# A change to a kernel

A Trainium2 kernel in raw Bass for eight cores. Each change is traced through the code before it is run; then its result is given, and at the end why.

## The inputs

From the reference program:

~~~python
kernel_name = 'mk_prb_d1_jaxref_2048_5a4065'
def setup_inputs(seed: int = 0):
    np.random.seed(seed)
    _w = jnp.asarray
    def _L0_attn_setup():
        import jax, jax.numpy as jnp
        import numpy as np
        NUM_HEADS = 16
        LN_EPS = 1e-05
        def _rope(x):
            S, D = (x.shape[-2], x.shape[-1])
            rot = D // 2
            inv_freq = 1.0 / 10000.0 ** (jnp.arange(0, rot, 2, dtype=jnp.float32) / rot)
            ang = jnp.arange(S, dtype=jnp.float32)[:, None] * inv_freq[None, :]
            ang = jnp.repeat(ang, 2, axis=-1)
            cos, sin = (jnp.cos(ang), jnp.sin(ang))
            xr, xp = (x[..., :rot], x[..., rot:])
            x1, x2 = (xr[..., 0::2], xr[..., 1::2])
            rot_half = jnp.stack((-x2, x1), axis=-1).reshape(xr.shape)
            xr = xr * cos + rot_half * sin
            return jnp.concatenate([xr, xp], axis=-1)
        key = jax.random.key(seed)
        k1, k2, k3 = jax.random.split(key, 3)
        B, S, D = (4, 2048, 2048)
        X = jax.random.normal(k1, (B, S, D), dtype=jnp.float32)
        ln_w = jnp.ones((D,), dtype=jnp.float32)
        ln_b = jnp.zeros((D,), dtype=jnp.float32)
        W_in = jax.random.normal(k2, (D, 3 * D), dtype=jnp.float32) * 0.02
        W_out = jax.random.normal(k3, (D, D), dtype=jnp.float32) * 0.02
        return {'X': X, 'ln_w': ln_w, 'ln_b': ln_b, 'W_in': W_in, 'W_out': W_out}
    _L0_attn_in = _L0_attn_setup()
    def _L0_ffn_setup():
        import jax, jax.numpy as jnp
        import numpy as np
        ZERO_POINT = 128.0
        def _dequant(wq, scale):
            return (wq.astype(jnp.float32) - ZERO_POINT) * scale[:, None]
        key = jax.random.key(seed)
        ks = jax.random.split(key, 7)
        H, I = (2048, 8192)
        B, S = (2, 2048)
        hidden_state = jax.random.normal(ks[0], (B, S, H), dtype=jnp.float32)
        gate_w = jax.random.randint(ks[1], (I, H), 0, 256, dtype=jnp.int32)
        up_w = jax.random.randint(ks[2], (I, H), 0, 256, dtype=jnp.int32)
        down_w = jax.random.randint(ks[3], (H, I), 0, 256, dtype=jnp.int32)
        gate_scale = jax.random.uniform(ks[4], (I,), dtype=jnp.float32) * 0.02
        up_scale = jax.random.uniform(ks[5], (I,), dtype=jnp.float32) * 0.02
        down_scale = jax.random.uniform(ks[6], (H,), dtype=jnp.float32) * 0.02
        return {'hidden_state': hidden_state, 'gate_w': gate_w, 'gate_scale': gate_scale, 'up_w': up_w, 'up_scale': up_scale, 'down_w': down_w, 'down_scale': down_scale}
    _L0_ffn_in = _L0_ffn_setup()
    _d = {
        "L0_attn_X": _L0_attn_in["X"],
        "L0_attn_ln_w": _L0_attn_in["ln_w"],
        "L0_attn_ln_b": _L0_attn_in["ln_b"],
        "L0_attn_W_in": _L0_attn_in["W_in"],
        "L0_attn_W_out": _L0_attn_in["W_out"],
        "L0_ffn_gate_w": _L0_ffn_in["gate_w"],
        "L0_ffn_gate_scale": _L0_ffn_in["gate_scale"],
        "L0_ffn_up_w": _L0_ffn_in["up_w"],
        "L0_ffn_up_scale": _L0_ffn_in["up_scale"],
        "L0_ffn_down_w": _L0_ffn_in["down_w"],
        "L0_ffn_down_scale": _L0_ffn_in["down_scale"],
    }
    _x0 = _d["L0_attn_X"]
    _d["L0_attn_X"] = jax.random.normal(jax.random.fold_in(jax.random.key(seed), 1), (4, 2048, 2048), dtype=_x0.dtype)
    del _x0
    return _d
~~~

## The kernel

This version passes the check below. Parts that the changes do not touch are left out, as marked.

~~~python
import math
from contextlib import ExitStack
import numpy as np
import ml_dtypes
import concourse.bass as bass
import concourse.mybir as mybir
from concourse.bass_utils import run_bass_kernel_spmd
F32 = mybir.dt.float32
BF16 = mybir.dt.bfloat16
AF = mybir.ActivationFunctionType
ALU = mybir.AluOpType
AX = mybir.AxisListType
BF = ml_dtypes.bfloat16
B, S, D, NH, DH, II = 4, 2048, 2048, 16, 128, 8192
ND = D // 128
NT = S // 128
NTO = 8
NI = II // 128
SCALE = 1.0 / math.sqrt(DH)
EPS = 1e-5
INV_D = 1.0 / D
def tiles_of(p):
    if p:
        return ([(k + x, t) for k, n in (("Q", 2), ("K", 4)) for t in range(n) for x in "RP"]
                + [("V", t) for t in range(16)])
    out = []
    for t in range(4):
        if t < 2:
            out += [("QR", t), ("QP", t)]
        out += [("KR", t), ("KP", t)] + [("V", 4 * t + i) for i in range(4)]
    return out
TILES = [tiles_of(p) for p in range(8)]
PLACE = [{t: i for i, t in enumerate(ts)} for ts in TILES]
TURNS = [[t for t in ts if t[0][1:] == "R"] for ts in TILES]
SQUARES = [("Q", 0, 0), ("Q", 1, 0), ("K", 0, 0), ("K", 1, 0), ("K", 0, 1), ("K", 1, 1)]
SQUARE_STEP = [20, 29, 39, 43, 47, 52]
NORM_STEP = [25, 28, 31, 35, 41, 42, 45, 46, 50, 51, 55, 58]
NORM_TURN = [False] * 4 + [True, False] * 3 + [True, True]
DEN_STEP = [5] * 7 + [7]
def plan_of(p):
    work = []
    for i, (kind, t) in enumerate(TILES[p]):
        work += [(0.5 if kind == "V" else 1.0, ("mm", i, c)) for c in range(ND)]
        if kind[1:] == "P":
# ... lines 45 to 52 left out
PLAN = [None] + [plan_of(p) for p in range(1, 8)]
EARLY = [0, 1, 2, 4, 5, 7]
FILL = [[] for _ in range(64)]
for _i in range(len(EARLY) * 14):
    FILL[24 + _i * 40 // (len(EARLY) * 14)].append((_i // 14, _i % 14))
LATE = [8, 9] + EARLY + [3, 6] + list(range(10, 32))
BATCHES = [[0], [1], [2], [3], [4, 5, 6, 7], [8, 9, 10, 11], [12, 13, 14, 15]]
class Program:
    def __init__(self, nc, st):
        self.nc = nc
        d = {}
        def din(name, shape, dtype):
            d[name] = nc.dram_tensor(name, shape, dtype, kind="ExternalInput").ap()
        din("xb", [S, D], F32)
        din("wip", [24, 128, 4096], F32)
        din("wop", [4, 128, 8192], F32)
        din("gbp", [32, 128, 4096], BF16)
        din("ubp", [32, 128, 4096], BF16)
# ... lines 71 to 80 left out
        d["out"] = nc.dram_tensor("out", [NTO * 128, D], F32, kind="ExternalOutput").ap()
        d["xns"] = nc.dram_tensor("xns", [128, ND, 1024], BF16, kind="Internal").ap()
        d["ctxs"] = nc.dram_tensor("ctxs", [NH, 128, 1024], BF16, kind="Internal").ap()
        self.d = d
        def at(name, shape, dtype, offset):
            return nc.alloc_sbuf_tensor_at(name, shape, dtype, offset=offset)
# ... lines 87 to 113 left out
        self.qm = at("qm", [128, 2], F32, c + 5632)
        self.km = at("km", [128, 2], F32, c + 5664)
        self.biasc = [at(f"biasc{i}", [128, 2], F32, c + 5696 + 32 * i) for i in range(2)]
        a = 22272
        self.xn2 = [at(f"xn2_{k}", [128, ND * 512], BF16, a + 16384 * k) for k in range(4)]
        self.cos = at("cos_sb", [128, S], F32, 87808)
        self.sin = at("sin_sb", [128, S], F32, 96000)
        self.k2 = [at(f"k2_{i}", [128, 2 * S], BF16, 104192 + 8192 * i) for i in range(2)]
        self.q2 = [at(f"q2_{i}", [128, 2 * 1024], BF16, 120576 + 4096 * i) for i in range(2)]
        self.v2 = [at(f"v2_{i}", [128, NT * 256], BF16, 128768 + 8192 * i) for i in range(2)]
        self.wbf = [at(f"wbf{i}", [128, 4096], BF16, 145152 + 8192 * i) for i in range(3)]
        self.wf32 = [at(f"wf32_{i}", [128, 512], F32, 169728 + 2048 * i) for i in range(4)]
        self.ebig = at("ebig", [128, 16 * 512], BF16, 177920)
        self.tsum = at("tsum", [128, 2048], F32, 194304)
        self.es = [at(f"es{i}", [128, 512], F32, 202496 + 2048 * i) for i in range(2)]
        self.rb = at("rb", [128, 512], F32, 206592)
        self.rraw = [at(f"rraw{i}", [128, 512], BF16, 208640 + 1024 * i) for i in range(2)]
        self.ra = [at(f"ra{i}", [128, 512], F32, 210688 + 2048 * i) for i in range(2)]
        self.rs = at("rs", [128, 512], F32, 214784)
        self.sqb = at("sqb", [128, 1024], BF16, 216832)
        self.ctx = [at(f"ctx{i}", [128, 2 * 1024], BF16, 218880 + 4096 * i) for i in range(2)]
        xt_at = [a + 32768, a + 40960, a + 49152, a + 57344, 177920, 186112, 194304, 112384,
                 a + 49152, a + 57344, 177920, 186112, 194304, 112384, 136960, 218880]
        self.xt = [at(f"xt{t}", [128, D], F32, o) for t, o in enumerate(xt_at)]
        self.xnst = [at("xnst0", [128, 8, 512], BF16, 136960), at("xnst1", [128, 8, 512], BF16, 218880)]
        self.bt = [at(f"bt{i}", [128, 128], F32, 202496 + 512 * i) for i in range(4)]
        self.ri = at("ri", [128, 512], F32, 206592)
        self.ctxf = at("ctxf", [128, NH * 1024], BF16, a)
        self.wob = [at(f"wob{i}", [128, 8192], BF16, a + 32768 + 16384 * i) for i in range(2)]
        self.wof = [[at(f"wof{w}{i}", [128, 512], F32, o + 2048 * i) for i in range(4)]
                    for w, o in enumerate((208640, 218880))]
        self.acc = at("out_acc", [128, NTO * D], F32, 87808)
        self.hfm = at("hfm", [128, NI * 512], BF16, a)
        self.xnfm = at("xnfm", [128, ND * 1024], BF16, 153344)
        self.wstage = at("wstage", [128, 16384], BF16, 186112)
        self.sgp = at("sgp", [128, 512], F32, 218880)
        self.sup = at("sup", [128, 512], F32, 220928)
        self.dsc = [at(f"dsc{i}", [128, 512], F32, 222976 + 2048 * i) for i in range(2)]
        ws = self.wstage
        self.gb2 = [ws[:, p * 4096:(p + 1) * 4096] for p in range(2)]
        self.ub2 = [ws[:, 8192 + p * 4096:8192 + (p + 1) * 4096] for p in range(2)]
        self.dw2 = [ws[:, q * 8192:(q + 1) * 8192] for q in range(2)]
        self.bank = [nc.alloc_psum_tensor(f"bank{i}", [128, 512], F32) for i in range(8)]
# ... lines 157 to 166 left out
        sem = lambda name: st.enter_context(nc.semaphore(name))
# ... lines 168 to 176 left out
        self.s_r2 = sem("s_r2")
        self.s_sc = sem("s_sc")
        self.s_xha = sem("s_xha")
        self.s_xhp = sem("s_xhp")
        self.s_bt = sem("s_bt")
        self.s_bT = sem("s_bT")
        self.s_ri = sem("s_ri")
        self.s_tr = sem("s_tr")
        self.s_te = sem("s_te")
        self.s_tn = sem("s_tn")
        self.s_xd = [sem(f"s_xd{i}") for i in range(2)]
        self.s_wl = [sem(f"s_wl{i}") for i in range(4)]
        self.s_wc = sem("s_wc")
        self.s_pj = sem("s_pj")
        self.s_ev = sem("s_ev")
        self.s_tu = sem("s_tu")
        self.s_ta = sem("s_ta")
        self.s_ts = sem("s_ts")
        self.s_ro = sem("s_ro")
        self.s_sq = sem("s_sq")
        self.s_nm = sem("s_nm")
        self.s_nr = sem("s_nr")
        self.s_bi = sem("s_bi")
        self.s_ms = sem("s_ms")
        self.s_ex = sem("s_ex")
        self.s_av = sem("s_av")
        self.s_sm = sem("s_sm")
        self.s_es = sem("s_es")
        self.s_dn = sem("s_dn")
        self.s_rc = sem("s_rc")
        self.s_cx = sem("s_cx")
        self.s_cd = [sem(f"s_cd{i}") for i in range(2)]
        self.s_cl = sem("s_cl")
        self.s_wol = [sem(f"s_wol{i}") for i in range(4)]
        self.s_woc = sem("s_woc")
        self.s_po = sem("s_po")
        self.s_poe = sem("s_poe")
        self.s_pf = sem("s_pf")
        self.s_pp = sem("s_pp")
        self.s_poa = sem("s_poa")
        self.s_xl = sem("s_xl")
        self.s_ds = [sem(f"s_ds{i}") for i in range(2)]
        self.s_r1p = sem("s_r1p")
        self.s_lg = [sem(f"s_lg{i}") for i in range(2)]
        self.s_lu = [sem(f"s_lu{i}") for i in range(2)]
        self.s_ld = [sem(f"s_ld{i}") for i in range(2)]
# ... lines 223 to 239 left out
    def evicted(self, p, tile):
        return 28 * p + PLACE[p][tile] + 1
    def turned(self, p, tile):
        return 6 * p + TURNS[p].index(tile) + 1
    def sync(self, e):
        d = self.d
        self.load_x(e, 0)
        for i, (name, dst) in enumerate([("lnwc", self.lnw), ("lnbc", self.lnb), ("idf", self.idf)]):
            e.dma_start(out=dst[:, :], in_=d[name][:, :]).then_inc(self.s_const[i], 16)
        for t in (1, 2, 3):
            self.load_x(e, t)
        self.load_w(e, 0)
        for i, (name, dst) in enumerate([("pmat", self.pm), ("cosp", self.cos), ("sinp", self.sin)]):
            e.dma_start(out=dst[:, :], in_=d[name][:, :]).then_inc(self.s_const[3 + i], 16)
        self.load_w(e, 1)
        for t in (4, 5, 6, 7):
            self.load_x(e, t)
        self.load_w(e, 2)
        e.wait_ge(self.s_tr, 16)
        for t in (8, 9):
            self.load_x(e, t)
        self.spill_x(e, 0)
        e.wait_ge(self.s_tr, 32)
        for t in (10, 11, 12, 13):
            self.load_x(e, t)
        self.spill_x(e, 1)
        e.wait_ge(self.s_xd[0], 32)
        self.load_x(e, 14)
        e.wait_ge(self.s_xd[1], 32)
        self.load_x(e, 15)
        self.load_w(e, 3)
        self.load_w(e, 4)
        for i, (name, dst) in enumerate([("gscp", self.gsc), ("uscp", self.usc)]):
            e.dma_start(out=dst[:, :], in_=d[name][:, :]).then_inc(self.s_const[6 + i], 16)
        for g in range(7):
            self.load_w(e, 3 * (g + 1) + 2)
            if g:
                self.spill_ctx(e, 2 * g - 1)
            if g < 6:
                self.load_w(e, 3 * (g + 2))
            self.spill_ctx(e, 2 * g)
            if g < 6:
                self.load_w(e, 3 * (g + 2) + 1)
        e.wait_ge(self.s_ro, 6 * 8)
        e.wait_ge(self.s_pj, 28 * 8)
        for n in range(8):
            self.load_wo(e, n)
        for q in range(2):
            e.wait_ge(self.s_cd[q], 16 * 6)
        for h in range(12):
            self.load_ctx(e, h)
        self.spill_ctx(e, 13)
        for n in range(8, 16):
            self.load_wo(e, n)
        for q in range(2):
            e.wait_ge(self.s_cd[q], 16 * 7)
            self.load_ctx(e, 12 + q)
        for n in range(16, 32):
            self.load_wo(e, n)
        e.wait_ge(self.s_cx, 32)
        for q in range(2):
            e.dma_start(out=self.xnfm[:, q * 8192:(q + 1) * 8192], in_=d["xns"][:, 8 * q:8 * q + 8, :]
                        ).then_inc(self.s_xl, 16)
        for n in range(32, 48):
            self.load_wo(e, n)
        for i in range(2):
            self.load_gu(e, 0, i)
        for n in range(48, 64):
            self.load_wo(e, n)
        e.wait_ge(self.s_woc, 64)
        for tg in range(2):
            for fg in range(2):
                if tg:
                    e.wait_ge(self.s_tv, 12 + 4 * fg)
                self.load_ds(e, tg, fg)
            for i in range(32):
                if tg or i >= 2:
                    self.load_gu(e, tg, i)
            for m in range(16):
                par = m % 2
                if m < 2:
                    e.wait_ge(self.s_u, tg * 64 + 64)
                else:
                    e.wait_ge(self.s_dp, tg * 16 + m - 1)
                e.dma_start(out=self.dw2[par], in_=d["dwp"][m, :, :]).then_inc(self.s_ld[par], 16)
                if m in (7, 11):
                    fg = m // 4 + 1
                    e.wait_ge(self.s_tv, tg * 16 + 4 * (fg - 1))
                    self.load_ds(e, tg, fg)
        e.wait_ge(self.s_st, 16 * 32)
    def load_x(self, e, t):
        e.dma_start(out=self.xt[t][:, :], in_=self.d["xb"][t * 128:(t + 1) * 128, :]).then_inc(self.s_ldx[t], 16)
    def load_w(self, e, j):
        for q in range(8):
            n = 8 * j + q
            if n >= 4:
                e.wait_ge(self.s_wc, n - 3)
            e.dma_start(out=self.wf32[n % 4][:, :], in_=self.d["wip"][j, :, q * 512:(q + 1) * 512]
                        ).then_inc(self.s_wl[n % 4], 16)
    def spill_x(self, e, k):
        for q in range(2):
            e.wait_ge(self.s_tn, 16 * k + 8 * q + 8)
            e.dma_start(out=self.d["xns"][:, 8 * q:8 * q + 8, k * 512:(k + 1) * 512], in_=self.xnst[q][:, :, :]
                        ).then_inc(self.s_xd[q], 16)
    def spill_ctx(self, e, h):
        e.wait_ge(self.s_cx, 2 * h + 2)
        e.dma_start(out=self.d["ctxs"][h, :, :], in_=self.ctx[h // 2 % 2][:, (h % 2) * 1024:(h % 2 + 1) * 1024]
                    ).then_inc(self.s_cd[h % 2], 16)
    def load_ctx(self, e, h):
        e.dma_start(out=self.ctxf[:, h * 1024:(h + 1) * 1024], in_=self.d["ctxs"][h, :, :]).then_inc(self.s_cl, 16)
    def load_wo(self, e, n):
        if n >= 4:
            e.wait_ge(self.s_woc, n - 3)
        e.dma_start(out=self.wof[n >= 16][n % 4][:, :], in_=self.d["wop"][n // 16, :, (n % 16) * 512:(n % 16 + 1) * 512]
                    ).then_inc(self.s_wol[n % 4], 16)
    def load_gu(self, e, tg, i):
        n, par = tg * 32 + i, i % 2
        if i < 2:
            if tg:
                e.wait_ge(self.s_dp, tg * 16)
        else:
            e.wait_ge(self.s_u, (n - 2) * 2 + 2)
        e.dma_start(out=self.gb2[par], in_=self.d["gbp"][i, :, :]).then_inc(self.s_lg[par], 16)
        e.dma_start(out=self.ub2[par], in_=self.d["ubp"][i, :, :]).then_inc(self.s_lu[par], 16)
    def load_ds(self, e, tg, fg):
        e.dma_start(out=self.dsc[fg % 2][:, :], in_=self.d["dsp"][fg, :, :]).then_inc(self.s_ds[fg % 2], 16)
    def tensor(self, e):
        self.first_tensor(e)
        self.attn_tensor(e)
        self.out_tensor(e)
        self.ffn_tensor(e)
    def first_tensor(self, e):
        e.wait_ge(self.s_const[2], 16)
        e.wait_ge(self.s_vconst, 4)
        for k in range(4):
# ... lines 375 to 388 left out
                    e.wait_ge(self.s_te, n - 3)
                    if n - 4 < 32:
                        e.wait_ge(self.s_tn, n - 3)
                for i in range(4):
                    m = e.transpose(self.pst[n % 4][:, i * 128:(i + 1) * 128],
                                    self.xt[4 * k + i][:, c * 128:(c + 1) * 128], self.idf[:, :])
                m.then_inc(self.s_tr, 1)
            for i, (kind, t) in enumerate(TILES[0]):
                if (t // 4 if kind == "V" else t) != k:
                    continue
                if i in (0, 2, 4):
                    e.wait_ge(self.s_wc, 4 * i + 8)
                if i == 0 or (kind, t) in (("QR", 1), ("KR", 2), ("KR", 3)):
                    e.wait_ge(self.s_te, 16 * k + 16)
                for c in range(ND):
                    self.proj_tensor(e, 0, i, c)
                if kind[1:] == "P":
                    self.turn_tensor(e, 0, TURNS[0].index((kind[0] + "R", t)))
                if kind == "V" and t in (8, 9, 10, 11):
                    for j in (2 * (t - 8), 2 * (t - 8) + 1):
                        self.norm_tensor(e, 0, j)
        for j in range(8, 12):
            self.norm_tensor(e, 0, j)
    def proj_tensor(self, e, p, i, c):
        kind, t = TILES[p][i]
        n = 28 * p + i
        if c == 0 and n >= 2:
            e.wait_ge(self.s_ev, n - 1)
        if kind == "V":
            m = e.matmul(self.pj[n % 2][:, 0:256],
                         self.xn2[t // 4][:, c * 512 + (t % 4) * 128:c * 512 + (t % 4) * 128 + 128],
                         self.wbf[2][:, c * 256:c * 256 + 256], start=(c == 0), stop=(c == ND - 1))
        else:
            half = 128 if kind[1] == "P" else 0
            m = e.matmul(self.pj[n % 2][:, :],
                         self.wbf[0 if kind[0] == "Q" else 1][:, c * 256 + half:c * 256 + half + 128],
                         self.xn2[t][:, c * 512:c * 512 + 512], start=(c == 0), stop=(c == ND - 1))
        if c == ND - 1:
            m.then_inc(self.s_pj, 1)
    def turn_tensor(self, e, p, r):
        n = 6 * p + r
        e.wait_ge(self.s_ev, self.evicted(p, TURNS[p][r]))
        if p == 0 and r == 0:
            e.wait_ge(self.s_const[3], 16)
        if n:
            e.wait_ge(self.s_ts, n)
        if p and r == 0:
            e.wait_ge(self.s_nr, 12 * p)
        e.matmul(self.ptu[:, :], self.pm[:, :], self.rraw[n % 2][:, :], start=True, stop=True
                 ).then_inc(self.s_tu, 1)
# ... lines 439 to 456 left out
    def nbank(self, p, j):
        return self.ptu if p and NORM_TURN[j] else self.pmi
    def attn_tensor(self, e):
        for n in range(64 * 8):
# ... lines 461 to 467 left out
            else:
                e.wait_ge(self.s_te, 64)
            e.matmul(self.psc[n % 2][:, :], self.k2[g % 2][:, hh * 2048 + kb * 128:hh * 2048 + (kb + 1) * 128],
                     self.q2[g % 2][:, hh * 1024 + qg * 512:hh * 1024 + qg * 512 + 512],
                     start=True, stop=True).then_inc(self.s_ms, 1)
            if g < 7:
                p = g + 1
                for what in PLAN[p][s]:
                    if what[0] == "mm":
                        i, c = what[1:]
                        if c == 0 and TILES[p][i] == ("QR", 0):
                            e.wait_ge(self.s_wc, 24 * p + 8)
                        if c == 0 and TILES[p][i] == ("KR", 0):
                            e.wait_ge(self.s_wc, 24 * p + 16)
                        if c == 0 and TILES[p][i] == ("V", 0):
                            e.wait_ge(self.s_wc, 24 * p + 24)
                        self.proj_tensor(e, p, i, c)
                    elif what[0] == "turn":
                        self.turn_tensor(e, p, what[1])
                    else:
                        self.norm_tensor(e, p, what[1])
            else:
                for k, h in FILL[s]:
                    self.early_tensor(e, k, h)
            if n >= 2:
                self.context_tensor(e, n - 2)
            if kb == DEN_STEP[g] and n >= 16:
                self.den_tensor(e, n // 16 - 1)
        self.context_tensor(e, 510)
        self.context_tensor(e, 511)
    def context_tensor(self, e, m):
        g, u, kb = m // 64, m // 16, m % 16
        hh = m % 64 // 32
        e.wait_ge(self.s_ex, m + 1)
        if m % 64 < 16:
            e.wait_ge(self.s_ev, self.evicted(g, ("V", kb)))
        if kb == 0 and u >= 2:
            e.wait_ge(self.s_cx, u - 1)
        e.matmul(self.pcx[u % 2][:, :], self.v2[g % 2][:, kb * 256 + hh * 128:kb * 256 + (hh + 1) * 128],
                 self.ebig[:, kb * 512:kb * 512 + 512], start=(kb == 0), stop=(kb == 15)).then_inc(self.s_av, 1)
    def den_tensor(self, e, u):
        e.wait_ge(self.s_es, u + 1)
        if u:
            e.wait_ge(self.s_rc, u)
        p = u // 4 + 1
        if u == 0:
            e.wait_ge(self.s_nr, 12)
        elif p < 8 and u % 4 in (1, 2):
            e.wait_ge(self.s_nr, 12 * p + (4 if u % 4 == 1 else 10))
        e.matmul(self.pmi[:, :], self.ones_f[:, :], self.es[u % 2][:, :], start=True, stop=True
                 ).then_inc(self.s_dn, 1)
    def early_tensor(self, e, k, h):
        if h == 0:
            if k == 0:
                e.wait_ge(self.s_ev, 28 * 8)
                e.wait_ge(self.s_cl, 16 * 14)
                e.wait_ge(self.s_woc, 16)
            if k >= 2:
                e.wait_ge(self.s_pp, k - 1)
        tb = EARLY[k]
        m = e.matmul(self.po[k % 2][:, :], self.ctxf[:, h * 1024 + tb * 128:h * 1024 + (tb + 1) * 128],
                     self.wob[0][:, h * 512:(h + 1) * 512], start=(h == 0), stop=(h == 13))
        if h == 13:
            m.then_inc(self.s_pf, 1)
    def out_tensor(self, e):
        e.wait_ge(self.s_woc, 32)
        e.wait_ge(self.s_pp, 5)
        for h in range(14):
            self.outproj(e, 0, h, 0)
        self.den_tensor(e, 31)
        e.wait_ge(self.s_pp, 6)
        for h in range(14):
            self.outproj(e, 1, h, 0)
        e.wait_ge(self.s_cx, 32)
        for i in (0, 1):
            for h in (14, 15):
                self.outproj(e, i, h, 0)
        for i in range(2, 32):
            if i in (16, 24):
                e.wait_ge(self.s_woc, 2 * i + 16)
            if i < 4:
                e.wait_ge(self.s_poe, i - 1)
            elif i < 10:
                e.wait_ge(self.s_poa, i - 3)
            else:
                e.wait_ge(self.s_poe, i - 7)
            first = 14 if i < 8 else 0
            for h in range(first, NH):
                self.outproj(e, i, h, first)
    def outproj(self, e, i, h, first):
        fg, tb = LATE[i] // NTO, LATE[i] % NTO
        m = e.matmul(self.po[i % 2][:, :], self.ctxf[:, h * 1024 + tb * 128:h * 1024 + (tb + 1) * 128],
                     self.wob[fg % 2][:, h * 512:(h + 1) * 512], start=(h == first), stop=(h == NH - 1))
        if h == NH - 1:
            m.then_inc(self.s_po, 1)
    def ffn_tensor(self, e):
        e.wait_ge(self.s_poe, 26)
        for tg in range(2):
            for ic in range(NI):
                isc, i2, sl = ic // 2, ic % 2, ic % 2
                n, par = tg * NI + ic, isc % 2
                for gate in (True, False):
# ... lines 570 to 582 left out
                    m.then_inc(self.s_g if gate else self.s_u, 1)
                    if gate and ic >= 2:
                        self.hsum_tensor(e, tg, ic - 2)
            self.hsum_tensor(e, tg, NI - 2)
            self.hsum_tensor(e, tg, NI - 1)
            for fg in range(4):
                for pc in range(4):
# ... lines 590 to 596 left out
                    for tb in range(4):
                        if pc == 0 and fg:
                            e.wait_ge(self.s_tv, tg * 16 + (fg - 1) * 4 + tb + 1)
                        for i in range(16):
                            m = e.matmul(self.pd[tb][:, :],
                                         self.hfm[:, (pc * 16 + i) * 512 + tb * 128:(pc * 16 + i) * 512 + tb * 128 + 128],
                                         self.dw2[par][:, i * 512:(i + 1) * 512],
                                         start=(pc == 0 and i == 0), stop=False)
                        if tb == 3:
                            m.then_inc(self.s_dp, 1)
# ... lines 607 to 609 left out
    def hsum_tensor(self, e, tg, ic):
        e.wait_ge(self.s_h, tg * NI + ic + 1)
        if ic == 0 and tg:
            e.wait_ge(self.s_he, tg)
        e.matmul(self.phs[:, :], self.ones_bb[:, :], self.hfm[:, ic * 512:(ic + 1) * 512],
                 start=(ic == 0), stop=(ic == NI - 1)).then_inc(self.s_hs, 1)
    def vmark(self, inst):
        inst.then_inc(self.s_vself, 1)
        self.nv += 1
    def vector(self, e):
        for dst, val in ((self.ones_bb, 1.0), (self.ones_f, 1.0), (self.n128, -128.0), (self.eps_c, EPS)):
            e.memset(dst[:, :], val).then_inc(self.s_vconst, 1)
        self.first_vector(e)
        self.attn_vector(e)
        self.ffn_vector(e)
# ... lines 625 to 673 left out
    def rows_vector(self, e, k):
        e.wait_ge(self.s_ri, k + 1)
        for c in range(ND):
            n = 16 * k + c
            if k and c % 8 == 0:
                e.wait_ge(self.s_xd[c // 8], 16)
            e.wait_ge(self.s_te, n + 1)
            e.tensor_mul(self.xnst[c // 8][:, c % 8, :], self.pst[n % 4][:, :], self.ri[:, :]
                         ).then_inc(self.s_tn, 1)
# ... lines 683 to 698 left out
    def norm_vector(self, e, p, j):
        kind, h, half = SQUARES[j // 2]
        o = (0 if kind == "Q" else 2 + 2 * half) + j % 2
        e.wait_ge(self.s_nm, 12 * p + j + 1)
        e.reduce_max(self.mx[:, h, o:o + 1], self.nbank(p, j)[:, :], axis=AX.X).then_inc(self.s_nr, 1)
    def bound_vector(self, e, p):
        e.wait_ge(self.s_nr, 12 * p + 12)
        self.vmark(e.reduce_max(self.qm[:, :], self.mx[:, :, 0:2], axis=AX.X))
        self.vmark(e.reduce_max(self.km[:, :], self.mx[:, :, 2:6], axis=AX.X))
        e.wait_ge(self.s_vself, self.nv)
        self.vmark(e.tensor_add(self.qm[:, :], self.qm[:, :], self.km[:, :]))
        e.wait_ge(self.s_vself, self.nv)
        if p >= 2:
            e.wait_ge(self.s_ex, 64 * (p - 1))
        e.tensor_scalar(self.biasc[p % 2][:, :], self.qm[:, :], -0.5 * SCALE, None, ALU.mult).then_inc(self.s_bi, 1)
    def attn_vector(self, e):
        for n in range(64 * 8):
            g, s, u, kb = n // 64, n % 64, n // 16, n % 16
            if kb == 0 and u:
                self.sum_vector(e, u - 1, 2)
            if kb == DEN_STEP[g] + (g < 7) and u:
                self.scale_vector(e, u - 1)
            if kb == 8:
# ... lines 722 to 734 left out
        for k in range(len(EARLY)):
            e.wait_ge(self.s_po, k + 3)
            a = self.acc[:, EARLY[k] * D:EARLY[k] * D + 512]
            e.tensor_add(a, a, self.po[k % 2][:, :]).then_inc(self.s_poa, 1)
# ... lines 739 to 757 left out
    def scale_vector(self, e, u):
# ... lines 759 to 765 left out
        if g < 7:
            if g >= 2:
                e.wait_ge(self.s_cd[h % 2], 16 * (g - 1))
            dst, o = self.ctx[g % 2], h % 2 * 1024 + qg * 512
        else:
# ... lines 771 to 805 left out
    def amark(self, inst):
        inst.then_inc(self.s_aself, 1)
        self.na += 1
    def scalar(self, e):
        self.first_scalar(e)
        self.attn_scalar(e)
        self.out_scalar(e)
        self.ffn_scalar(e)
    def first_scalar(self, e):
# ... lines 815 to 822 left out
        for k in range(4):
# ... lines 824 to 828 left out
            for c in range(ND):
                n = 16 * k + c
                e.wait_ge(self.s_tr, n + 1)
                e.activation(self.xn2[k][:, c * 512:(c + 1) * 512], self.pst[n % 4][:, :], AF.Identity,
                             bias=self.lnb[:, c:c + 1], scale=self.lnw[:, c:c + 1]).then_inc(self.s_te, 1)
            for i, (kind, t) in enumerate(TILES[0]):
                if (t // 4 if kind == "V" else t) != k:
                    continue
                self.evict_scalar(e, 0, i)
                if kind == "KP" and k < 3:
                    self.stats_scalar(e, 4 + k)
                if kind == "V" and t in (7, 8, 9, 10):
                    self.square_scalar(e, 0, t - 7)
        self.square_scalar(e, 0, 4)
        self.square_scalar(e, 0, 5)
    def stats_scalar(self, e, b):
        ts = BATCHES[b]
        lo, hi = ts[0], ts[-1] + 1
        e.wait_ge(self.s_mv, hi)
        self.amark(e.activation(self.lnv[:, lo:hi], self.mv[:, lo:hi, 1], AF.Ln, bias=self.eps_c[:, :]))
        e.wait_ge(self.s_aself, self.na)
        e.activation(self.rstd[:, lo:hi], self.lnv[:, lo:hi], AF.Exp, scale=-0.5).then_inc(self.s_rs, 1)
        e.wait_ge(self.s_v1, b + 1)
        self.amark(e.activation(self.ln2[:, lo:hi], self.v1[:, lo:hi], AF.Ln, bias=self.eps_c[:, :]))
        e.wait_ge(self.s_aself, self.na)
        e.activation(self.ir2[:, lo:hi], self.ln2[:, lo:hi], AF.Exp, scale=0.5)
        e.activation(self.r2[:, lo:hi], self.ln2[:, lo:hi], AF.Exp, scale=-0.5).then_inc(self.s_r2, 1)
# ... lines 856 to 874 left out
    def square_scalar(self, e, p, j):
        kind, h, half = SQUARES[j]
        if 6 * p + j:
            e.wait_ge(self.s_nm, 12 * p + 2 * j)
        e.wait_ge(self.s_ro, self.turned(p, (kind + "R", 2 * half + 1)))
        e.wait_ge(self.s_ev, self.evicted(p, (kind + "P", 2 * half + 1)))
        if kind == "Q":
            src = self.q2[p % 2][:, h * 1024:(h + 1) * 1024]
        else:
            src = self.k2[p % 2][:, h * 2048 + half * 1024:h * 2048 + half * 1024 + 1024]
        e.activation(self.sqb[:, :], src, AF.Square).then_inc(self.s_sq, 1)
    def attn_scalar(self, e):
        for n in range(64 * 8):
# ... lines 888 to 898 left out
            if g < 7:
                for what in PLAN[g + 1][s]:
                    if what[0] == "mm" and what[2] == ND - 1:
                        self.evict_scalar(e, g + 1, what[1])
                if s in SQUARE_STEP:
# ... lines 904 to 910 left out
    def out_scalar(self, e):
        for i in [0, 1] + list(range(8, 32)):
            fg, tb = LATE[i] // NTO, LATE[i] % NTO
            e.wait_ge(self.s_po, i + 1)
            e.activation(self.acc[:, tb * D + fg * 512:tb * D + fg * 512 + 512], self.po[i % 2][:, :], AF.Copy
                         ).then_inc(self.s_poe, 1)
    def ffn_scalar(self, e):
        d = self.d
        for tg in range(2):
            for ic in range(NI):
                n, sl = tg * NI + ic, ic % 2
                e.wait_ge(self.s_g, n + 1)
                if ic:
                    e.wait_ge(self.s_h, n)
                elif tg == 0:
                    e.wait_ge(self.s_woc, 64)
                elif tg:
                    e.wait_ge(self.s_ga, 16 * tg)
                e.activation(self.sgp[:, :], self.pg[sl][:, :], AF.Silu, scale=self.gsc[:, ic:ic + 1]
                             ).then_inc(self.s_sg, 1)
                e.wait_ge(self.s_u, n + 1)
                e.activation(self.sup[:, :], self.pu[sl][:, :], AF.Identity, scale=self.usc[:, ic:ic + 1]
                             ).then_inc(self.s_su, 1)
            for fg in range(4):
                for t4 in range(4):
                    n, t = tg * 16 + fg * 4 + t4, tg * 4 + t4
                    if n:
                        e.wait_ge(self.s_ax, n)
                    e.dma_start(out=self.xst[:, :], in_=d["xb"][t * 128:(t + 1) * 128, fg * 512:(fg + 1) * 512]
                                ).then_inc(self.s_xs, 16)
                    e.wait_ge(self.s_ad, n + 1)
                    e.dma_start(out=d["out"][t * 128:(t + 1) * 128, fg * 512:(fg + 1) * 512],
                                in_=self.acc[:, t * D + fg * 512:t * D + fg * 512 + 512]).then_inc(self.s_st, 16)
    def gpsimd(self, e):
        self.cast_pool(e, 0)
        self.cast_pool(e, 1)
        self.turn_pool(e, 0, 0)
        self.rows_pool(e, 1)
        self.cast_pool(e, 2)
        self.turn_pool(e, 0, 1)
        self.turn_pool(e, 0, 2)
        self.turn_pool(e, 0, 3)
        self.rows_pool(e, 2)
        self.cast_pool(e, 3)
        self.turn_pool(e, 0, 4)
        self.rows_pool(e, 3)
        self.turn_pool(e, 0, 5)
        self.cast_pool(e, 4)
        for g in range(7):
            p = g + 1
            for s in range(64):
                for what in PLAN[p][s]:
                    if what[0] == "turn":
                        self.turn_pool(e, p, what[1])
                if s < 16 and s % 2:
                    self.cast_part(e, 3 * p + 2, s // 2)
                if p < 7 and 16 <= s < 32 and s % 2:
                    self.cast_part(e, 3 * p + 3, (s - 16) // 2)
                if p < 7 and 40 <= s < 56 and s % 2:
                    self.cast_part(e, 3 * p + 4, (s - 40) // 2)
        e.wait_ge(self.s_pj, 28 * 8)
        for n in range(32):
            self.cast_out(e, n)
        for n in range(32, 64):
            if n % 16 == 0:
                e.wait_ge(self.s_po, 10 if n == 32 else 16)
            self.cast_out(e, n)
        for tg in range(2):
            for ic in range(NI):
                n = tg * NI + ic
                e.wait_ge(self.s_su, n + 1)
                if ic == 0:
                    if tg:
                        e.wait_ge(self.s_dt, 16 * tg)
                    else:
                        e.wait_ge(self.s_po, 32)
                e.tensor_mul(self.hfm[:, ic * 512:(ic + 1) * 512], self.sgp[:, :], self.sup[:, :]
                             ).then_inc(self.s_h, 1)
            for fg in range(4):
                for tb in range(4):
                    n, t = tg * 16 + fg * 4 + tb, tg * 4 + tb
                    a = self.acc[:, t * D + fg * 512:t * D + fg * 512 + 512]
                    e.wait_ge(self.s_tv, n + 1)
                    e.tensor_add(a, a, self.sgp[:, :]).then_inc(self.s_ga, 1)
    def cast_out(self, e, n):
        e.wait_ge(self.s_wol[n % 4], 16 * (n // 4 + 1))
        e.tensor_copy(self.wob[n // 16 % 2][:, (n % 16) * 512:(n % 16 + 1) * 512], self.wof[n >= 16][n % 4][:, :]
                      ).then_inc(self.s_woc, 1)
    def cast_pool(self, e, j):
        for q in range(8):
            self.cast_part(e, j, q)
    def cast_part(self, e, j, q):
        p, w, n = j // 3, j % 3, 8 * j + q
        e.wait_ge(self.s_wl[n % 4], 16 * (n // 4 + 1))
        if q == 0 and p:
            e.wait_ge(self.s_pj, self.evicted(p - 1, (("QP", 1), ("KP", 3), ("V", 15))[w]))
        e.tensor_copy(self.wbf[w][:, q * 512:(q + 1) * 512], self.wf32[n % 4][:, :]).then_inc(self.s_wc, 1)
    def rows_pool(self, e, k):
        e.wait_ge(self.s_sc, 4 + k)
        for t in range(4 * k, 4 * k + 4):
            e.tensor_scalar(self.xt[t][:, :], self.xt[t][:, :], self.sc[:, t:t + 1], self.nm[:, t:t + 1],
                            ALU.mult, ALU.add).then_inc(self.s_xhp, 1)
    def turn_pool(self, e, p, r):
        kind, t = TURNS[p][r]
        n = 6 * p + r
        e.wait_ge(self.s_ev, self.evicted(p, (kind, t)))
        if n == 0:
            e.wait_ge(self.s_const[4], 16)
        if n >= 2:
            e.wait_ge(self.s_ro, n - 1)
        e.tensor_mul(self.ra[n % 2][:, :], self.rraw[n % 2][:, :], self.cos[:, t * 512:(t + 1) * 512]
                     ).then_inc(self.s_ta, 1)
def build_program():
    nc = bass.Bass("TRN2", target_bir_lowering=False)
    with ExitStack() as st:
        p = Program(nc, st)
        with nc.Block() as blk:
            blk.sync(p.sync)
            blk.tensor(p.tensor)
            blk.vector(p.vector)
            blk.scalar(p.scalar)
            blk.gpsimd(p.gpsimd)
    return nc
def host_prep(inputs):
    X = np.asarray(inputs["L0_attn_X"], dtype=np.float32)
# ... lines 1036 to 1044 left out
    ds = np.asarray(inputs["L0_ffn_down_scale"], dtype=np.float32)
    wip = np.empty((24, 128, 4096), np.float32)
    turned = np.concatenate([np.arange(0, 64), np.arange(128, 192), np.arange(192, 256), np.arange(64, 128)])
    for g in range(8):
        for w, base in enumerate((0, 2048, 4096)):
            blk = W_in[:, base + 2 * g * 128: base + 2 * g * 128 + 256]
            if w < 2:
                blk = blk[:, turned]
            wip[g * 3 + w] = blk.reshape(16, 128, 256).transpose(1, 0, 2).reshape(128, 4096)
    wop = np.empty((4, 128, 8192), np.float32)
    for fg in range(4):
        blk = W_out[:, fg * 512:(fg + 1) * 512]
        wop[fg] = blk.reshape(16, 128, 512).transpose(1, 0, 2).reshape(128, 8192)
    def pack_gu(wq):
        a = wq.astype(np.float32).astype(BF)
        a = a.reshape(32, 256, 16, 128)
        return np.ascontiguousarray(a.transpose(0, 3, 2, 1)).reshape(32, 128, 4096)
# ... lines 1062 to 1066 left out
    shared = dict(
        wip=wip, wop=wop, gbp=gbp, ubp=ubp, dwp=dwp,
        lnwc=np.ascontiguousarray(ln_w.reshape(ND, 128).T),
        lnbc=np.ascontiguousarray(ln_b.reshape(ND, 128).T),
# ... lines 1071 to 1096 left out
def kernel(**inputs):
    in_maps = host_prep(inputs)
    nc = build_program()
    res = run_bass_kernel_spmd(nc, in_maps, core_ids=list(range(8)))
    Y = np.empty((B, S, D), np.float32)
    for c in range(8):
        b, qh = c // 2, c % 2
        off = qh * 1024
        Y[b, off:off + 1024, :] = res.results[c]["out"]
    return Y
~~~

## The check

Each version is built for the chip and then run in the instruction-level simulator with its race detector on. The run must end, and the outputs must be finite and agree with the reference within bounds. A version can fail by a data race, a semaphore race, a deadlock, NaN or inf, wrong values, a read of memory that it has not written, or a refusal by the build. The simulator fills memory that was never written with NaN and refuses most reads of bytes that still belong to an earlier tile.

## Change 1, to the kernel above

~~~diff
--- before.py
+++ after.py
@@ -122,7 +122,6 @@
         self.q2 = [at(f"q2_{i}", [128, 2 * 1024], BF16, 120576 + 4096 * i) for i in range(2)]
         self.v2 = [at(f"v2_{i}", [128, NT * 256], BF16, 128768 + 8192 * i) for i in range(2)]
         self.wbf = [at(f"wbf{i}", [128, 4096], BF16, 145152 + 8192 * i) for i in range(3)]
-        self.wf32 = [at(f"wf32_{i}", [128, 512], F32, 169728 + 2048 * i) for i in range(4)]
         self.ebig = at("ebig", [128, 16 * 512], BF16, 177920)
         self.tsum = at("tsum", [128, 2048], F32, 194304)
         self.es = [at(f"es{i}", [128, 512], F32, 202496 + 2048 * i) for i in range(2)]
@@ -140,8 +139,6 @@
         self.ri = at("ri", [128, 512], F32, 206592)
         self.ctxf = at("ctxf", [128, NH * 1024], BF16, a)
         self.wob = [at(f"wob{i}", [128, 8192], BF16, a + 32768 + 16384 * i) for i in range(2)]
-        self.wof = [[at(f"wof{w}{i}", [128, 512], F32, o + 2048 * i) for i in range(4)]
-                    for w, o in enumerate((208640, 218880))]
         self.acc = at("out_acc", [128, NTO * D], F32, 87808)
         self.hfm = at("hfm", [128, NI * 512], BF16, a)
         self.xnfm = at("xnfm", [128, ND * 1024], BF16, 153344)
@@ -185,8 +182,7 @@
         self.s_te = sem("s_te")
         self.s_tn = sem("s_tn")
         self.s_xd = [sem(f"s_xd{i}") for i in range(2)]
-        self.s_wl = [sem(f"s_wl{i}") for i in range(4)]
-        self.s_wc = sem("s_wc")
+        self.s_wd = [sem(f"s_wd{i}") for i in range(3)]
         self.s_pj = sem("s_pj")
         self.s_ev = sem("s_ev")
         self.s_tu = sem("s_tu")
@@ -207,8 +203,7 @@
         self.s_cx = sem("s_cx")
         self.s_cd = [sem(f"s_cd{i}") for i in range(2)]
         self.s_cl = sem("s_cl")
-        self.s_wol = [sem(f"s_wol{i}") for i in range(4)]
-        self.s_woc = sem("s_woc")
+        self.s_wo = [sem(f"s_wo{i}") for i in range(4)]
         self.s_po = sem("s_po")
         self.s_poe = sem("s_poe")
         self.s_pf = sem("s_pf")
@@ -248,13 +243,10 @@
             e.dma_start(out=dst[:, :], in_=d[name][:, :]).then_inc(self.s_const[i], 16)
         for t in (1, 2, 3):
             self.load_x(e, t)
-        self.load_w(e, 0)
         for i, (name, dst) in enumerate([("pmat", self.pm), ("cosp", self.cos), ("sinp", self.sin)]):
             e.dma_start(out=dst[:, :], in_=d[name][:, :]).then_inc(self.s_const[3 + i], 16)
-        self.load_w(e, 1)
         for t in (4, 5, 6, 7):
             self.load_x(e, t)
-        self.load_w(e, 2)
         e.wait_ge(self.s_tr, 16)
         for t in (8, 9):
             self.load_x(e, t)
@@ -267,46 +259,30 @@
         self.load_x(e, 14)
         e.wait_ge(self.s_xd[1], 32)
         self.load_x(e, 15)
-        self.load_w(e, 3)
-        self.load_w(e, 4)
         for i, (name, dst) in enumerate([("gscp", self.gsc), ("uscp", self.usc)]):
             e.dma_start(out=dst[:, :], in_=d[name][:, :]).then_inc(self.s_const[6 + i], 16)
         for g in range(7):
-            self.load_w(e, 3 * (g + 1) + 2)
             if g:
                 self.spill_ctx(e, 2 * g - 1)
-            if g < 6:
-                self.load_w(e, 3 * (g + 2))
             self.spill_ctx(e, 2 * g)
-            if g < 6:
-                self.load_w(e, 3 * (g + 2) + 1)
         e.wait_ge(self.s_ro, 6 * 8)
         e.wait_ge(self.s_pj, 28 * 8)
-        for n in range(8):
-            self.load_wo(e, n)
         for q in range(2):
             e.wait_ge(self.s_cd[q], 16 * 6)
         for h in range(12):
             self.load_ctx(e, h)
         self.spill_ctx(e, 13)
-        for n in range(8, 16):
-            self.load_wo(e, n)
         for q in range(2):
             e.wait_ge(self.s_cd[q], 16 * 7)
             self.load_ctx(e, 12 + q)
-        for n in range(16, 32):
-            self.load_wo(e, n)
         e.wait_ge(self.s_cx, 32)
         for q in range(2):
             e.dma_start(out=self.xnfm[:, q * 8192:(q + 1) * 8192], in_=d["xns"][:, 8 * q:8 * q + 8, :]
                         ).then_inc(self.s_xl, 16)
-        for n in range(32, 48):
-            self.load_wo(e, n)
         for i in range(2):
             self.load_gu(e, 0, i)
-        for n in range(48, 64):
-            self.load_wo(e, n)
-        e.wait_ge(self.s_woc, 64)
+        for fg in range(4):
+            e.wait_ge(self.s_wo[fg], 64)
         for tg in range(2):
             for fg in range(2):
                 if tg:
@@ -329,13 +305,6 @@
         e.wait_ge(self.s_st, 16 * 32)
     def load_x(self, e, t):
         e.dma_start(out=self.xt[t][:, :], in_=self.d["xb"][t * 128:(t + 1) * 128, :]).then_inc(self.s_ldx[t], 16)
-    def load_w(self, e, j):
-        for q in range(8):
-            n = 8 * j + q
-            if n >= 4:
-                e.wait_ge(self.s_wc, n - 3)
-            e.dma_start(out=self.wf32[n % 4][:, :], in_=self.d["wip"][j, :, q * 512:(q + 1) * 512]
-                        ).then_inc(self.s_wl[n % 4], 16)
     def spill_x(self, e, k):
         for q in range(2):
             e.wait_ge(self.s_tn, 16 * k + 8 * q + 8)
@@ -343,15 +312,12 @@
                         ).then_inc(self.s_xd[q], 16)
     def spill_ctx(self, e, h):
         e.wait_ge(self.s_cx, 2 * h + 2)
+        if h >= 2:
+            e.wait_ge(self.s_cd[h % 2], 16 * (h // 2))
         e.dma_start(out=self.d["ctxs"][h, :, :], in_=self.ctx[h // 2 % 2][:, (h % 2) * 1024:(h % 2 + 1) * 1024]
                     ).then_inc(self.s_cd[h % 2], 16)
     def load_ctx(self, e, h):
         e.dma_start(out=self.ctxf[:, h * 1024:(h + 1) * 1024], in_=self.d["ctxs"][h, :, :]).then_inc(self.s_cl, 16)
-    def load_wo(self, e, n):
-        if n >= 4:
-            e.wait_ge(self.s_woc, n - 3)
-        e.dma_start(out=self.wof[n >= 16][n % 4][:, :], in_=self.d["wop"][n // 16, :, (n % 16) * 512:(n % 16 + 1) * 512]
-                    ).then_inc(self.s_wol[n % 4], 16)
     def load_gu(self, e, tg, i):
         n, par = tg * 32 + i, i % 2
         if i < 2:
@@ -397,7 +363,7 @@
                 if (t // 4 if kind == "V" else t) != k:
                     continue
                 if i in (0, 2, 4):
-                    e.wait_ge(self.s_wc, 4 * i + 8)
+                    e.wait_ge(self.s_wd[i // 2], 32)
                 if i == 0 or (kind, t) in (("QR", 1), ("KR", 2), ("KR", 3)):
                     e.wait_ge(self.s_te, 16 * k + 16)
                 for c in range(ND):
@@ -476,11 +442,11 @@
                     if what[0] == "mm":
                         i, c = what[1:]
                         if c == 0 and TILES[p][i] == ("QR", 0):
-                            e.wait_ge(self.s_wc, 24 * p + 8)
+                            e.wait_ge(self.s_wd[0], 32 * (p + 1))
                         if c == 0 and TILES[p][i] == ("KR", 0):
-                            e.wait_ge(self.s_wc, 24 * p + 16)
+                            e.wait_ge(self.s_wd[1], 32 * (p + 1))
                         if c == 0 and TILES[p][i] == ("V", 0):
-                            e.wait_ge(self.s_wc, 24 * p + 24)
+                            e.wait_ge(self.s_wd[2], 32 * (p + 1))
                         self.proj_tensor(e, p, i, c)
                     elif what[0] == "turn":
                         self.turn_tensor(e, p, what[1])
@@ -521,7 +487,7 @@
             if k == 0:
                 e.wait_ge(self.s_ev, 28 * 8)
                 e.wait_ge(self.s_cl, 16 * 14)
-                e.wait_ge(self.s_woc, 16)
+                e.wait_ge(self.s_wo[0], 64)
             if k >= 2:
                 e.wait_ge(self.s_pp, k - 1)
         tb = EARLY[k]
@@ -530,7 +496,7 @@
         if h == 13:
             m.then_inc(self.s_pf, 1)
     def out_tensor(self, e):
-        e.wait_ge(self.s_woc, 32)
+        e.wait_ge(self.s_wo[1], 64)
         e.wait_ge(self.s_pp, 5)
         for h in range(14):
             self.outproj(e, 0, h, 0)
@@ -544,7 +510,7 @@
                 self.outproj(e, i, h, 0)
         for i in range(2, 32):
             if i in (16, 24):
-                e.wait_ge(self.s_woc, 2 * i + 16)
+                e.wait_ge(self.s_wo[i // 8], 64)
             if i < 4:
                 e.wait_ge(self.s_poe, i - 1)
             elif i < 10:
@@ -923,7 +889,7 @@
                 if ic:
                     e.wait_ge(self.s_h, n)
                 elif tg == 0:
-                    e.wait_ge(self.s_woc, 64)
+                    e.wait_ge(self.s_po, 32)
                 elif tg:
                     e.wait_ge(self.s_ga, 16 * tg)
                 e.activation(self.sgp[:, :], self.pg[sl][:, :], AF.Silu, scale=self.gsc[:, ic:ic + 1]
@@ -942,39 +908,39 @@
                     e.dma_start(out=d["out"][t * 128:(t + 1) * 128, fg * 512:(fg + 1) * 512],
                                 in_=self.acc[:, t * D + fg * 512:t * D + fg * 512 + 512]).then_inc(self.s_st, 16)
     def gpsimd(self, e):
-        self.cast_pool(e, 0)
-        self.cast_pool(e, 1)
+        self.weights_pool(e, 0)
+        self.weights_pool(e, 1)
+        self.weights_pool(e, 2)
         self.turn_pool(e, 0, 0)
         self.rows_pool(e, 1)
-        self.cast_pool(e, 2)
         self.turn_pool(e, 0, 1)
         self.turn_pool(e, 0, 2)
         self.turn_pool(e, 0, 3)
         self.rows_pool(e, 2)
-        self.cast_pool(e, 3)
+        self.weights_pool(e, 3)
         self.turn_pool(e, 0, 4)
         self.rows_pool(e, 3)
         self.turn_pool(e, 0, 5)
-        self.cast_pool(e, 4)
+        self.weights_pool(e, 4)
         for g in range(7):
             p = g + 1
             for s in range(64):
                 for what in PLAN[p][s]:
                     if what[0] == "turn":
                         self.turn_pool(e, p, what[1])
-                if s < 16 and s % 2:
-                    self.cast_part(e, 3 * p + 2, s // 2)
-                if p < 7 and 16 <= s < 32 and s % 2:
-                    self.cast_part(e, 3 * p + 3, (s - 16) // 2)
-                if p < 7 and 40 <= s < 56 and s % 2:
-                    self.cast_part(e, 3 * p + 4, (s - 40) // 2)
+                if s == 1:
+                    self.weights_pool(e, 3 * p + 2)
+                if p < 7 and s == 17:
+                    self.weights_pool(e, 3 * p + 3)
+                if p < 7 and s == 41:
+                    self.weights_pool(e, 3 * p + 4)
         e.wait_ge(self.s_pj, 28 * 8)
-        for n in range(32):
-            self.cast_out(e, n)
-        for n in range(32, 64):
-            if n % 16 == 0:
-                e.wait_ge(self.s_po, 10 if n == 32 else 16)
-            self.cast_out(e, n)
+        for fg in range(4):
+            if fg >= 2:
+                e.wait_ge(self.s_po, 10 if fg == 2 else 16)
+            for q in range(4):
+                e.dma_start(out=self.wob[fg % 2][:, q * 2048:(q + 1) * 2048],
+                            in_=self.d["wop"][fg, :, q * 2048:(q + 1) * 2048]).then_inc(self.s_wo[fg], 16)
         for tg in range(2):
             for ic in range(NI):
                 n = tg * NI + ic
@@ -992,19 +958,13 @@
                     a = self.acc[:, t * D + fg * 512:t * D + fg * 512 + 512]
                     e.wait_ge(self.s_tv, n + 1)
                     e.tensor_add(a, a, self.sgp[:, :]).then_inc(self.s_ga, 1)
-    def cast_out(self, e, n):
-        e.wait_ge(self.s_wol[n % 4], 16 * (n // 4 + 1))
-        e.tensor_copy(self.wob[n // 16 % 2][:, (n % 16) * 512:(n % 16 + 1) * 512], self.wof[n >= 16][n % 4][:, :]
-                      ).then_inc(self.s_woc, 1)
-    def cast_pool(self, e, j):
-        for q in range(8):
-            self.cast_part(e, j, q)
-    def cast_part(self, e, j, q):
-        p, w, n = j // 3, j % 3, 8 * j + q
-        e.wait_ge(self.s_wl[n % 4], 16 * (n // 4 + 1))
-        if q == 0 and p:
+    def weights_pool(self, e, j):
+        p, w = j // 3, j % 3
+        if p:
             e.wait_ge(self.s_pj, self.evicted(p - 1, (("QP", 1), ("KP", 3), ("V", 15))[w]))
-        e.tensor_copy(self.wbf[w][:, q * 512:(q + 1) * 512], self.wf32[n % 4][:, :]).then_inc(self.s_wc, 1)
+        for h in range(2):
+            e.dma_start(out=self.wbf[w][:, h * 2048:(h + 1) * 2048], in_=self.d["wip"][j, :, h * 2048:(h + 1) * 2048]
+                        ).then_inc(self.s_wd[w], 16)
     def rows_pool(self, e, k):
         e.wait_ge(self.s_sc, 4 + k)
         for t in range(4 * k, 4 * k + 4):
~~~

### Trace

1. Hunks in order.
 - Buffers `wf32` and `wof` go.
 - Semaphores `s_wl`, `s_wc`, `s_wol`, `s_woc` become `s_wd[3]` and `s_wo[4]` (10 names out, 7 in).
 - `sync` loses every `load_w` and `load_wo`, and ends its prologue on `s_wo[fg] >= 64`.
 - `spill_ctx` gains a wait on `s_cd`.
 - TensorE waits move to `s_wd` and `s_wo`.
 - `ffn_scalar` waits `s_po >= 32` instead of `s_woc >= 64`.
 - GpSimd now issues DMAs from `wip`/`wop` (F32) straight into `wbf`/`wob` (BF16); the casts are removed.

2. Is a casting DMA legal? `weights_pool` runs on the gpsimd queue with an F32 source and BF16 destination. The Trainium skill's DMA page allows a cast during DMA on the GpSimd path only, and that is the queue used. Shapes: `wbf[w][:, h*2048:(h+1)*2048]` is [128, 2048], as is `wip[j, :, ...]`; h=0,1 covers 4096. For `wob`, q=0..3 covers 8192. The destinations are SBUF.

3. Counts of `s_wd[w]`. Each call posts 2 × 16 = 32. First trip: j=0,1,2 give 32 on each; `first_tensor` waits `s_wd[i // 2] >= 32` at i=0, 2, 4, which are QR0, KR0, V0 in `TILES[0]`, so w=0,1,2. Middle: p=3, j=9,10,11 bring each to 128 = 32*(3+1). Last: p=7 gives 256. j=3p+2 for p=1..7 gives w=2; j=3p+3 and 3p+4 under `p < 7` give w=0,1 for p+1, with j=3 and 4 issued before the loop. All 24 weight blocks are issued once.

4. Can increments of two rounds mix on one `s_wd`? A DMA's increments arrive piecemeal, so a partial sum proves nothing. Round p is issued only after `s_pj` reaches `evicted(p - 1, ...)`, posted by a matmul that itself follows TensorE's wait for the full 32*p. So only the two DMAs of one round are in flight, and the wait asks for both sums.

5. Overwrite of `wbf`. For w=0 the last reader is QP1 (p=0: place 9, threshold 10); for w=1 KP3 (place 23, threshold 24); for w=2 V15 (place 27, threshold 28). For p≥1, QP1 is place 3, KP3 place 11, V15 place 27. Each is the last reader of its buffer, and `s_pj` is attached to its final matmul; matmuls complete in program order. The casts used to hold these same thresholds at q==0; all eight columns blocks are behind it now as well.

6. First writes of `wbf`, which carry no wait for p=0. `wbf` spans 145152..169728. The `xt` tiles nearest are 136960..145152 and 177920 up; `v2[1]` ends at 145152. No earlier user holds these bytes.

7. Could GpSimd block in a new order? `cast_pool(2)` sat after `rows_pool(1)`; now the p=0 DMAs are issued first and wait for nothing. `weights_pool(3)` and `(4)` stand where `cast_pool(3)` and `(4)` stood. In the loop s==1, 17, 41 are the steps of the old first casts (s=1, 17, 41 with q=0), after the same `turn_pool` calls. The set of blocking waits shrank, so no new cycle arises here.

8. Waits removed from `sync`: `s_wc` and `s_woc` thresholds. Which buffers did they protect besides the staging ones? The `xt` reloads keep `s_tr >= 16`, `s_tr >= 32`, `s_xd >= 32`. xt8/9 reuse xt2/3 (transposed in k=0), xt10..13 reuse xt4..7 (transposed in k=1). xt14 and xt15 reuse `xnst0/1`, held by both `s_xd` waits. Those close directly.

9. `spill_ctx` with the new wait: `e.wait_ge(self.s_cd[h % 2], 16 * (h // 2))`. h=2 waits 16 on parity 0, after spill 0; h=12 waits 96, after spills 0..10 even; h=13 waits 96 on parity 1. Each value is the sum of spills already issued, so no hang. Does it matter? `scale_vector` waits `16 * (g - 1)`, and the later `s_cd[0] >= 96` comes with spill 12 issued; without serialisation spill 12's partial increments could fill the count. Now spill 12 starts only at 96, so the threshold means exactly spills 0..10.

10. `wob` writes. `wob[0]` is 55040..71424 and `wob[1]` 71424..87808, over `xn2[2]`, `xn2[3]` and old `xt`. GpSimd waits `s_pj >= 224` first, the final projection. fg=2 rewrites `wob[0]` after `s_po >= 10`: LATE places 0,1 are fg1, 2..9 are fg0, so ten increments end all fg0 reads, with the early passes earlier on the same engine. fg=3 rewrites `wob[1]` after 16: places 10..15 are fg1. Both close.

11. Reads of `wob`: `early_tensor` waits `s_wo[0] >= 64` (4 × 16), `out_tensor` waits `s_wo[1]`, then `s_wo[i // 8]` at i=16 → 2 and i=24 → 3. Each `fg` has its own semaphore, so partial counts of neighbours cannot mix.

12. The riskiest place: `sync` loads `xnfm` and `gb2`/`ub2` without the `s_woc` waits once between. `xnfm` is 153344..186112 over `wbf[1]`, `wbf[2]` and part of `ebig`; `gb2[0]` 186112, `gb2[1]` 194304, `ub2[0]` 202496..210688, `ub2[1]` 210688..218880, over `ebig`, `tsum`, `es`, `rb`, `rraw`, `ra`, `rs`, `sqb`. Is each old use finished? `s_pj >= 224` ends the `wbf` reads; `s_ro >= 48` ends the rotary buffers; `s_cx >= 32` follows the last context matmul, den 31 and the last scaling, hence `ebig`, `es`, `tsum`, `rb`. `sqb` is read by norm matmuls whose reductions on VectorE precede the later scalings. The bodies of `scale_vector` and `sum_vector` are partly left out; the printed `s_cx >= 32` wait stands before the loads.

13. `sgp` (218880) and `dsc` (222976) lie over `ctx`. `ffn_scalar` waits `s_po >= 32`; those matmuls follow `s_cl >= 224`, issued by `sync` after `s_cd >= 112` on both parities, so all 14 spills have left `ctx`. `load_ds` is on `sync` itself, after those waits. `hfm` over `ctxf`/`wob` keeps GpSimd's `s_po >= 32`.

14. Hang through the tail? `sync` waits `s_wo[3] >= 64`, needing `s_po >= 16`. The out-projection needs `s_cl` (issued earlier) and VectorE/ScalarE evacuations, none needing later `sync` work. `xnfm` and the first two gate loads are issued before. No cycle.

15. Leftover names: no printed line still uses `wf32`, `wof`, `s_wc`, `s_woc`, `s_wl` or `s_wol`. Left-out lines (in `ffn_tensor`, `attn_vector` and others) cannot be checked for them.

16. Weighing: no fault follows from the printed lines. The riskiest new access is the early `gb2`/`ub2` load over attention buffers, closed by `e.wait_ge(self.s_cx, 32)` with `s_ro >= 48`; next is the casting DMA into `wbf`, closed by the `s_pj` wait. The forecast is that the version passes.

Verdict before the run: it passes the check (chance of passing: 86 in 100).

### Result

The version passed the check. It also gave the right result on a Trainium2 chip.

## Why change 1 passed

A near version failed with a semaphore race:

~~~text
SemaphoreRace: DVE (I-15593) waits for semaphore $164 s_cd0 >= 16, which can be met by SP (I-175) (incremented it to 16) and also by SP (I-179) (incremented it to 32): on hardware the wait may pass after either.
~~~

From that version to this one:

~~~diff
--- before.py
+++ after.py
@@ -313,4 +313,6 @@
     def spill_ctx(self, e, h):
         e.wait_ge(self.s_cx, 2 * h + 2)
+        if h >= 2:
+            e.wait_ge(self.s_cd[h % 2], 16 * (h // 2))
         e.dma_start(out=self.d["ctxs"][h, :, :], in_=self.ctx[h // 2 % 2][:, (h % 2) * 1024:(h % 2 + 1) * 1024]
                     ).then_inc(self.s_cd[h % 2], 16)
~~~

The easiest break was the spill counts. The printed scaling code waits `e.wait_ge(self.s_cd[h % 2], 16 * (g - 1))`, and for g=2 that is `s_cd0` >= 16, meaning the spill of head 0 has left `ctx[0]`. Spill 2 increments the same semaphore and needs only `s_cx` >= 6, which is reached during g=1, before that wait.

The near version lacks only the two added lines, and its message shows the effect: DVE waits for `s_cd0` >= 16, which SP I-175 (to 16) and SP I-179 (to 32) can both meet. These are the spills of heads 0 and 2, the first two that `sync` posts on `s_cd[0]`. The Trainium skill's DMA page states the rule: with two DMAs in flight on one semaphore, the later one's early engine increments can fill the count.

`e.wait_ge(self.s_cd[h % 2], 16 * (h // 2))` issues spill 2 only at 16, spill 12 at 96, so each threshold has one meaning. It adds no hang, since each value counts spills already issued.

Before the change, `load_w` calls stood between the spills. Their `s_wc` waits followed later DMAs of the same queue, and that likely proved the earlier spill landed, as a semaphore write lands after earlier writes of its engine. Removing them removed that order.

The trace in hindsight. The forecast was right. Step 9 decided it: it ran the new wait at h=2, 12 and 13 and named partial increments of a later spill as the danger. It illustrated this with `sync`'s wait for 96; the near version's message names the DVE wait for 16, whose line step 9 quotes only in passing. Step 8 listed what the removed waits protected and did not see that they likely also ordered the spills. Steps 12 and 15 leaned on left-out lines of `scale_vector`, `sum_vector` and `ffn_tensor`; the pass settles that no removed name remains there and that the early `gb2` load raises no race in the simulator. The casting DMA is settled by the build and the chip run.

To carry over. When loads and their waits are removed from a queue, check whether those waits were what kept two later DMAs on one semaphore apart, and whether each partial-count threshold still has a single set of increments that can meet it.
